# A change to a kernel

A Trainium2 kernel in raw Bass. Each change is traced through the code before it is run; then its result is given, and at the end why.

## The inputs

From the reference program:

~~~python
kernel_name = 'mk_decoder_postln_d2_seqx_r8_d99d10'
~~~

The reference program's inputs, by name, type and shape:

~~~text
x: float32 [64, 128, 128]
ctx_1024: float32 [64, 77, 128]
fside_BxSxS2_0: float32 [64, 128, 77]
mask_BxSxS2_ik1: int32 [64, 128, 77]
L0_attn_fw_Win: float32 [128, 512]
L0_attn_fw_convw: float32 [256, 4]
L0_attn_fw_convb: float32 [256]
L0_attn_fw_Wx: float32 [256, 40]
L0_attn_fw_Wdt: float32 [8, 256]
L0_attn_fw_bdt: float32 [256]
L0_attn_fw_Alog: float32 [256, 16]
L0_attn_fw_D: float32 [256]
L0_attn_fw_Wout: float32 [256, 128]
L0_attn_bw_Win: float32 [128, 512]
L0_attn_bw_convw: float32 [256, 4]
L0_attn_bw_convb: float32 [256]
L0_attn_bw_Wx: float32 [256, 40]
L0_attn_bw_Wdt: float32 [8, 256]
L0_attn_bw_bdt: float32 [256]
L0_attn_bw_Alog: float32 [256, 16]
L0_attn_bw_D: float32 [256]
L0_attn_bw_Wout: float32 [256, 128]
L0_attn_fwn_w: float32 [128]
L0_attn_fwn_b: float32 [128]
L0_attn_fin_w: float32 [128]
L0_attn_fin_b: float32 [128]
L0_attn_ff_W1: float32 [128, 256]
L0_attn_ff_b1: float32 [256]
L0_attn_ff_W2: float32 [256, 128]
L0_attn_ff_b2: float32 [128]
L0_xattn_wq_k: float32 [128, 128]
L0_xattn_wq_b: float32 [128]
L0_xattn_wk_k: float32 [128, 128]
L0_xattn_wk_b: float32 [128]
L0_xattn_wv_k: float32 [128, 128]
L0_xattn_wv_b: float32 [128]
L0_xattn_wo_k: float32 [128, 128]
L0_xattn_wo_b: float32 [128]
L0_ffn_ln1_g: float32 [128]
L0_ffn_ln1_b: float32 [128]
L0_ffn_ln2_g: float32 [128]
L0_ffn_ln2_b: float32 [128]
L0_ffn_wq: float32 [128, 128]
L0_ffn_bq: float32 [128]
L0_ffn_wk: float32 [128, 128]
L0_ffn_bk: float32 [128]
L0_ffn_wv: float32 [128, 128]
L0_ffn_bv: float32 [128]
L0_ffn_wo: float32 [128, 128]
L0_ffn_bo: float32 [128]
L0_ffn_gate_w: float32 [128, 8]
L0_ffn_gate_b: float32 [8]
L0_ffn_w1: float32 [8, 128, 512]
L0_ffn_b1: float32 [8, 512]
L0_ffn_w2: float32 [8, 512, 128]
L0_ffn_b2: float32 [8, 128]
L1_attn_Wq: float32 [128, 128]
L1_attn_Wk: float32 [128, 128]
L1_attn_Wv: float32 [128, 128]
L1_attn_Wo: float32 [128, 128]
L1_attn_qn_w: float32 [8]
L1_attn_kn_w: float32 [8]
L1_xattn_wq_w: float32 [128, 128]
L1_xattn_wq_b: float32 [128]
L1_xattn_wk_w: float32 [128, 128]
L1_xattn_wk_b: float32 [128]
L1_xattn_wv_w: float32 [128, 128]
L1_xattn_wv_b: float32 [128]
L1_xattn_wo_w: float32 [128, 128]
L1_xattn_wo_b: float32 [128]
L1_ffn_clip_x: float32 [1]
L1_ffn_clip_down: float32 [1]
L1_ffn_w_gate: float32 [352, 128]
L1_ffn_w_up: float32 [352, 128]
L1_ffn_w_down: float32 [128, 352]
~~~

## The kernel

This version passes the check below. Parts that the changes do not touch are left out, as marked.

~~~python
from contextlib import ExitStack
import numpy as np
import concourse.bass as bass
from concourse import mybir
F32 = mybir.dt.float32
BF16 = mybir.dt.bfloat16
I32 = mybir.dt.int32
ALU = mybir.AluOpType
ACT = mybir.ActivationFunctionType
AX = mybir.AxisListType
P = 128
B, S, D = 64, 128, 128
S2 = 77
H, DH = 16, 8
GB = 4
NG = B // GB
# ... lines 17 to 20 left out
        self.sem, self.per = sem, per
    def at(self, t, j=0):
        v = t * self.per + j
        return max(v, 0) if isinstance(v, int) else v
class Chain:
    def __init__(self, sem):
        self.sem, self.base, self.n = sem, 0, 0
# ... lines 28 to 45 left out
    body(eng, chain, turns - 1)
    chain.start(base + chain.n)
    tail(eng, chain)
def attention(nc, const, banks, tag, x_in, x_out, wq, wk, wv, wo, scale, bq=None, bk=None, bv=None, bo=None,
              ctx=None, mask=None, gate=None, ln=None, rms=None, normed=True):
    sk = S if ctx is None else S2
    kt = GB * sk
    PARTS, ROWS = 3, 6 * DH
    K_TIMES = (3, 2, 1)
    VC, VT = 16, 32
    VW = H // 2 * VC
    TURNS = NG // 2
# ... lines 58 to 73 stand in the diff
    nu = {u: n for n, u in enumerate(uses)}
# ... lines 75 to 80 stand in the diff
        def sem(name, per=1):
            return Count(nc.alloc_semaphore(f"{tag}_{name}"), per)
        dram_q = nc.dram_tensor(f"{tag}_q_parts", (2, PARTS, P, GT), BF16, kind="Internal").ap()
        dram_k = nc.dram_tensor(f"{tag}_k_parts", (2, sum(K_TIMES), P, kt), BF16, kind="Internal").ap()
        w = sb("w", [P, 4, D])
        bqk = sb("bqk", [P, 2])
        bvb = sb("bvb", [P, D])
        bor = sb("bor", [1, D])
        lnw = sb("lnw", [P, 2, D])
        xp = sb("xp", [P, 2, GB, D])
        xr = sb("xr", [P, 2, GB, D])
        cx = sb("cx", [P, GB, D]) if ctx is not None else None
        mi = sb("mi", [P, GB, S2], I32) if mask is not None else None
        neg = sb("neg", [P, 2, GB, S2]) if mask is not None else None
        gp = sb("gp", [P, 2, GB, S2]) if gate is not None else None
        xn = sb("xn", [P, GB, D]) if ln is not None else None
        xT = sb("xT", [P, GT])
        cT = sb("cT", [P, kt]) if ctx is not None else xT
        qf = sb("qf", [P, 2, GT])
        qr = sb("qr", [P, 2, GT])
        qp = sb("qp", [P, 2, PARTS, GT], BF16)
        qtok = sb("qtok", [P, 2, GB, D]) if rms else None
        sq = sb("sq", [P, 2, GB * D]) if rms else None
        ms = sb("ms", [P, 3, 2, GB * H]) if rms else None
        eps = sb("eps", [P, 1]) if rms else None
        Qs = sb("Qs", [P, 2, H, GT], BF16)
        Ks = sb("Ks", [P, 2, H, kt], BF16)
        vS = sb("vS", [P, 2, GB, D])
        vB = sb("vB", [P, 2, H, VT])
        sm = sb("sm", [P, 2, H, S2]) if mask is not None else None
        den = sb("den", [P, 8, H]) if gate is not None else None
        nm = sb("nm", [P, 2, 3, H])
        nmp = sb("nmp", [P, 2, PARTS, H], BF16)
        nmT = sb("nmT", [P, 2, S], BF16)
        pT = sb("pT", [P, 2, H, S])
        ou = sb("ou", [P, 2, S])
        rden = sb("rden", [P, H])
        on = sb("on", [P, D])
        oT = sb("oT", [P, S])
        r = sb("r", [P, 2, D])
        stat = sb("stat", [P, 2, 8])
        var = sb("var", [P, 2, 2])
        lst = sb("lst", [P, GB, 8]) if ln is not None else None
        lvar = sb("lvar", [P, 2, GB]) if ln is not None else None
        s_w = sem("weights"); s_setup = sem("setup"); s_zero = sem("zeroed"); s_xp = sem("x_loaded"); s_xr = [sem(f"residual_loaded{l}", 16) for l in range(2)]
        s_xpfree = sem("x_used"); s_pb = sem("proj_written", NU); s_pf = sem("proj_evacuated", NU)
        s_hi = sem("hi_ready", 2); s_r1 = sem("rest1_ready", 2)
        s_mid = sem("mid_ready", 2); s_lo = sem("lo_ready", 2)
        s_ps = sem("parts_stored", 16 * (PARTS + 1)); s_stk = sem("stack_loaded", 16 * (PARTS + 1))
        s_ln = sem("front_var", 1); s_lp = sem("front_pow", 1); s_xn = sem("front_norm", 1)
        s_neg = sem("neg_ready"); s_sq = sem("squares", 2); s_ms = sem("sums_of_squares", 2); s_rt = sem("roots"); s_qn = sem("qk_normed", 2)
        s_S = sem("scores", 4); s_Sf = sem("scores_used", 4); s_nmp = sem("max_parts"); s_T = sem("max_transposed")
        s_nmT = sem("max_rows"); s_st = sem("shifted", 4); s_e = sem("exp", 4)
        s_gp = [sem(f"gate_loaded{l}", 16) for l in range(2)]; s_tw = sem("weights_turned", 4); s_ev = sem("weights_copied", 4)
        s_mx = sem("row_maxima", 4) if mask is not None else None
        s_pg = sem("gated", 4); s_vb = sem("values_spread"); s_pv = sem("pv", 4); s_ou = sem("pv_evacuated")
        s_ot = sem("out_turned"); s_on = sem("out_normed"); s_o2 = sem("out_turned_back"); s_oT = sem("oT")
        s_y = sem("y"); s_r = sem("residual"); s_v = sem("var"); s_pw = sem("pow"); s_xo = sem("x_done") if normed else s_r
        s_store = sem("stored"); s_bq = sem("q_bias_scaled"); s_dve = nc.alloc_semaphore(f"{tag}_dve_done")
        s_pool = nc.alloc_semaphore(f"{tag}_pool_chain")
        s_step = nc.alloc_semaphore(f"{tag}_passed")
        s_use = s_st if gate is None else s_S
        bankS, bankT, bankO, bankP, bankM, bankY = banks[0:2], banks[2:4], banks[4], banks[5], banks[6], banks[7]
        bankMb = bankM.bitcast(BF16)
        NZ = 2 + (gate is None) + (sk < P)
        NW = sum(1 for t in (bq, bk, bv, bo) if t is not None) + 4 + (2 if ln is not None else 0) + (2 if rms else 0)
# ... lines 147 to 155 left out
        def _(sp):
# ... lines 157 to 164 left out
            if rms:
                for j, t in enumerate(rms):
# ... lines 167 to 171 left out
            if ln is not None:
                for j, t in enumerate(ln):
                    load_w(lnw[:, j, :], t.rearrange("(a d) -> a d", a=1).to_broadcast([P, D]))
            def load_x(g, par):
                sp.wait_ge(s_xpfree.sem, s_xpfree.at(g))
                sp.sem_inc(s_step, 1)
                sp.dma_start(xp[:, par], x_g[g]).then_inc(s_xp.sem, 16)
                if ctx is not None:
                    sp.dma_start(cx[0:S2], ctx.rearrange("(g b) t d -> g t b d", b=GB)[g]).then_inc(s_xp.sem, 16)
                if mask is not None:
                    sp.dma_start(mi[:], mask.rearrange("(g b) t d -> g t b d", b=GB)[g]).then_inc(s_xp.sem, 16)
            def load_gate(g, par):
                if gate is not None:
# ... lines 185 to 196 stand in the diff
                at = 0
# ... lines 198 to 203 stand in the diff
                for parts in K_TIMES:
                    fill(Qs[at * DH:(at + parts) * DH, par], dram_q[par, 0:parts])
                    at += parts
                fill(Ks[0:ROWS, par], dram_k[par])
            def residual(g, par):
                sp.wait_ge(s_store.sem, s_store.at((g - 1) * 16))
                sp.sem_inc(s_step, 1)
                sp.dma_start(xr[:, par], x_g[g]).then_inc(s_xr[par].sem, 16)
            def store(g, par):
                sp.wait_ge(s_xo.sem, s_xo.at((g + 1) * GB))
                sp.sem_inc(s_step, 1)
                sp.dma_start(o_g[g], xr[:, par]).then_inc(s_store.sem, 16)
# ... lines 216 to 234 stand in the diff
            turn(TURNS - 1, last=True)
            for l in range(2):
                store(NG - 2 + l, l)
            sp.wait_ge(s_store.sem, NG * 16)
        @block.tensor
        def _(pe):
            pe.wait_ge(s_w.sem, 16 * NW)
            def use(g, u):
                pe.wait_ge(s_pf.sem, s_pf.at(g, nu[u]))
            def done(ins):
                ins.then_inc(s_pb.sem, 1)
            def prep(u, g, par):
                use(g, u)
                if u == "x":
                    if ln is not None:
                        pe.wait_ge(s_xn.sem, s_xn.at(g + 1))
                    else:
                        pe.wait_ge(s_xp.sem, (g + 1) * 16 * LOADS)
                    for b in range(GB):
                        src = xn[:, b, :] if ln is not None else xp[:, par, b, :]
                        ins = pe.transpose(bankP[:, b * S:(b + 1) * S], src, ident[:])
                if u == "c":
                    for b in range(GB):
                        ins = pe.transpose(bankP[:, b * S2:(b + 1) * S2], cx[0:S2, b, :], ident[0:S2, 0:S2])
                if u == "q":
                    ins = pe.matmul(bankP[:], w[:, 0, :], xT[:], start=True, stop=True)
                if u == "k":
                    ins = pe.matmul(bankP[:, 0:kt], w[:, 1, :], cT[:], start=True, stop=True)
                if u in ("qt", "kt"):
                    for b in range(GB):
                        ins = pe.matmul(bankP[:, b * S:(b + 1) * S], xT[:, b * S:(b + 1) * S], w[:, 0 if u == "qt" else 1, :],
                                        start=True, stop=True)
                if u in ("qn", "kn"):
                    t = 0 if u == "qn" else 1
                    pe.wait_ge(s_qn.sem, s_qn.at(g, t + 1))
                    for b in range(GB):
                        ins = pe.transpose(bankP[:, b * S:(b + 1) * S], qtok[:, t, b, :], ident[:])
                if u == "v":
                    for b in range(GB):
                        ins = pe.matmul(bankP[0:sk, b * D:(b + 1) * D], cT[:, b * sk:(b + 1) * sk], w[:, 2, :],
                                        start=True, stop=True)
                done(ins)
            def scores(i, lb, c):
                b, l, q = 8 * i + lb, lb // GB, lb % GB
                if c == 0 and q == 0:
                    pe.wait_ge(s_stk.sem, s_stk.at(2 * i + l + 1))
                pe.wait_ge(s_Sf.sem, s_Sf.at(b, c + 1 - 2))
                for h in range(4):
                    hh = 4 * c + h
                    ins = pe.matmul(bankS[c % 2][:, h * sk:(h + 1) * sk], Qs[:, l, hh, q * S:(q + 1) * S],
                                    Ks[:, l, hh, q * sk:(q + 1) * sk], start=True, stop=True)
                ins.then_inc(s_S.sem, 1)
            def turn_max(b, lb):
                pe.wait_ge(s_nmp.sem, s_nmp.at(b + 1))
                pe.wait_ge(s_r.sem, s_r.at(b - 3))
                pe.sem_inc(s_step, 1)
                pe.transpose(bankMb[0:PARTS * H, 0:S], nmp[:, lb % 2].rearrange("p a h -> p (a h)"),
                             identb[:]).then_inc(s_T.sem, 1)
            def shifted(b, lb, c):
                l, q = lb // GB, lb % GB
# ... lines 295 to 309 left out
            def values(b, lb, c):
# ... lines 311 to 313 left out
                if gate is not None:
# ... lines 315 to 332 left out
            def out(b):
                pe.wait_ge(s_oT.sem, s_oT.at(b + 1))
                pe.wait_ge(s_r.sem, s_r.at(b))
                if gate is None:
# ... lines 337 to 341 left out
            def step(i, lb, c, live):
# ... lines 343 to 345 left out
                if gate is not None:
                    if live(1):
                        turn_weights(b - 1, (lb - 1) % 8, c)
                elif c == 0:
                    if live(2):
                        shifted(b - 2, (lb - 2) % 8, 3)
                    if live(1):
                        turn_max(b - 1, (lb - 1) % 8)
                elif live(1):
                    shifted(b - 1, (lb - 1) % 8, c - 1)
                if live(2):
                    values(b - 2, (lb - 2) % 8, c)
                if c == 1 and live(3):
                    turn_out(b - 3)
                if c == out_at and live(4):
                    out(b - 4)
# ... lines 362 to 378 stand in the diff
                turn(i)
            turn(TURNS - 1, last=True)
            for k in range(TAIL):
                for c in range(4):
                    step(TURNS, k, c, lambda n: k < n)
        @block.scalar
        def _(act):
            act.wait_ge(s_w.sem, 16 * NW)
            if rms or bq is not None:
                act.activation(bqk[:, 0:1], bqk[:, 0:1], ACT.Copy, scale=scale).then_inc(s_bq.sem, 1)
                act.wait_ge(s_bq.sem, 1)
# ... lines 390 to 392 left out
            def prep(u, g, par):
                if u == "x":
                    evac(g, "x", xT[:], bankP[:])
                if u == "c":
                    evac(g, "c", cT[:], bankP[:, 0:kt])
                if u in ("qt", "kt"):
                    t = 0 if u == "qt" else 1
                    act.wait_ge(s_pb.sem, s_pb.at(g, nu[u] + 1))
                    act.wait_ge(s_ms.sem, s_ms.at(g - 1, t + 1))
                    act.activation(sq[:, t, :], bankP[:], ACT.Square).then_inc(s_sq.sem, 1)
                    act.wait_ge(s_pf.sem, s_pf.at(g - 1, nu["qn" if t == 0 else "kn"] + 1))
                    evac(g, u, qtok[:, t].rearrange("p b d -> p (b d)"), bankP[:])
                if u in ("q", "k", "qn", "kn"):
                    t = 0 if u[0] == "q" else 1
                    n, bias = ((GT, bq), (kt, bk))[t]
                    act.wait_ge(s_lo.sem, s_lo.at(g - 1, t + 1))
                    k = {"scale": scale} if t == 0 else {}
                    if rms:
                        k = {"scale": bqk[:, t:t + 1]}
                    elif bias is not None:
                        k["bias"] = bqk[:, t:t + 1]
                    evac(g, u, qf[:, t, 0:n], bankP[:, 0:n], **k)
            def root(g):
                act.wait_ge(s_ms.sem, s_ms.at(g + 1))
                act.wait_ge(s_qn.sem, s_qn.at(g))
                act.activation(ms[:, 1], ms[:, 0], ACT.Sqrt, scale=1.0 / DH, bias=eps[:]).then_inc(s_rt.sem, 1)
# ... lines 419 to 431 left out
            def step(i, lb, c, live):
# ... lines 433 to 437 left out
                if gate is not None:
                    if c == 0 and live(1):
                        exp_rows(b - 1, (lb - 1) % 8, 3)
                    if c > 0 and live(0):
                        exp_rows(b, lb, c - 1)
                else:
                    if c == 0 and live(2):
                        exp(b - 2, (lb - 2) % 8, 3)
                    if c > 0 and live(1):
                        exp(b - 1, (lb - 1) % 8, c - 1)
                if c == 0 and live(4):
                    act.wait_ge(s_o2.sem, s_o2.at(b - 4 + 1))
# ... lines 450 to 473 stand in the diff
            turn(TURNS - 1, last=True)
            for k in range(TAIL):
                for c in range(4):
                    step(TURNS, k, c, lambda n: k < n)
        @block.vector
        def _(dve):
            dve.memset(Ks[:], 0.0).then_inc(s_zero.sem, 1)
            if gate is None:
                dve.memset(nmT[:], 0.0).then_inc(s_zero.sem, 1)
            if sk < P:
                dve.memset(pT[:], 0.0).then_inc(s_zero.sem, 1)
# ... lines 485 to 516 left out
            def squares(v, ch, g, t):
                v.wait_ge(s_sq.sem, s_sq.at(g, t + 1))
                v.wait_ge(s_rt.sem, s_rt.at(g))
                v.tensor_reduce(ms[:, 0, t, :].rearrange("p (b h) -> p b h", h=H),
                                sq[:, t, :].rearrange("p (b d h) -> p b h d", d=DH, h=H), AX.X, ALU.add).then_inc(s_ms.sem, 1)
            def rms_norm(v, ch, g):
                v.wait_ge(s_rt.sem, s_rt.at(g + 1))
                v.reciprocal(ms[:, 2], ms[:, 1]).then_inc(ch.sem, 1)
                v.wait_ge(ch.sem, ch.next())
                for t in range(2):
                    v.wait_ge(s_pf.sem, s_pf.at(g, nu["qt" if t == 0 else "kt"] + 1))
                    q4 = qtok[:, t].rearrange("p b (d h) -> p b d h", d=DH)
                    v.tensor_tensor(q4, q4, ms[:, 2, t, :].rearrange("p (b h) -> p b h", h=H).unsqueeze(2).to_broadcast([P, GB, DH, H]), ALU.mult).then_inc(s_qn.sem, 1)
            def high(v, ch, g, t):
                n = (GT, kt)[t]
                v.wait_ge(s_ps.sem, s_ps.at(g))
                v.wait_ge(s_pf.sem, s_pf.at(g, nu[(Q, K)[t]] + 1))
                v.tensor_copy(qp[:, t, 0, 0:n], qf[:, t, 0:n]).then_inc(s_hi.sem, 1)
            def middle(v, ch, g, t):
                n = (GT, kt)[t]
# ... lines 537 to 543 left out
                    ins = v.tensor_tensor(vS[0:sk, par], src, bvb[0:sk, :].unsqueeze(1).to_broadcast([sk, GB, D]), ALU.add)
                else:
                    ins = v.tensor_copy(vS[0:sk, par], src)
                ins.then_inc(s_pf.sem, 1)
            work = [(slot["v"] + later["v"], value_rows), (part_slot[0] + later["high"], lambda v, ch, g, par: high(v, ch, g, 0)),
                    (part_slot[1] + later["high"], lambda v, ch, g, par: high(v, ch, g, 1)),
                    (part_slot[0] + later["middle"], lambda v, ch, g, par: middle(v, ch, g, 0)),
                    (part_slot[1] + later["middle"], lambda v, ch, g, par: middle(v, ch, g, 1))]
            if ln is not None:
                work += [(norm_at[0], front_stats), (norm_at[1], front_norm)]
            if mask is not None:
                work += [(1, masks)]
# ... lines 556 to 562 stand in the diff
                v.wait_ge(s_S.sem, s_S.at(b, c + 1))
                if c == 0 and gate is None:
                    v.wait_ge(s_T.sem, s_T.at(b - 1))
                src = bankS[c % 2][:, 0:4 * sk].rearrange("p (h k) -> p h k", h=4)
                if mask is not None:
                    hs = slice(4 * c, 4 * c + 4)
                    if c == 0:
                        v.wait_ge(s_tw.sem, s_tw.at(b - 1))
                    v.tensor_tensor(sm[:, p, hs, :], src, neg[:, l, q, :].unsqueeze(1).to_broadcast([P, 4, S2]),
                                    ALU.add).then_inc(s_Sf.sem, 1)
                    v.wait_ge(s_Sf.sem, s_Sf.at(b, c + 1))
                    v.tensor_reduce(nm[:, p, 0, hs], sm[:, p, hs, :], AX.X, ALU.max, negate=True).then_inc(s_mx.sem, 1)
# ... lines 575 to 586 left out
            def maxima_rows(v, ch, b, lm):
                v.wait_ge(s_T.sem, s_T.at(b + 1))
                v.wait_ge(s_st.sem, s_st.at(b - 1))
                v.tensor_copy(nmT[0:PARTS * H, lm % 2, :], bankMb[0:PARTS * H, 0:S]).then_inc(s_nmT.sem, 1)
# ... lines 591 to 594 left out
            def weighted(v, ch, b, lm):
# ... lines 596 to 598 left out
                if gate is not None:
                    v.wait_ge(s_e.sem, s_e.at(b + 1))
                v.reciprocal(rden[:], o[:, :, DH] if gate is None else den[:, lm, :].rearrange("p (a u j) -> p a j u", a=2, u=2)).then_inc(ch.sem, 1)
                v.wait_ge(ch.sem, ch.next())
                v.tensor_tensor(heads(on[:]), o[:, :, 0:DH], rden[:].unsqueeze(2).to_broadcast([P, H, DH]),
# ... lines 604 to 622 left out
            def norm(v, ch, b, lm):
# ... lines 624 to 626 left out
            def step(v, ch, i, lb, c, live):
                b = 8 * i + lb
                if live(0):
                    maximum(v, ch, b, lb, c)
                    if c == 3 and gate is None:
                        split_maxima(v, ch, b, lb)
                if c == 0 and live(1) and gate is None:
                    maxima_rows(v, ch, b - 1, (lb - 1) % 8)
                if gate is not None:
                    if c == 0 and live(2):
                        weights_copied(v, ch, b - 2, (lb - 2) % 8, 3)
                    if c > 0 and live(1):
                        weights_copied(v, ch, b - 1, (lb - 1) % 8, c - 1)
                if c == 1 and normed and live(5):
                    norm(v, ch, b - 5, (lb - 5) % 8)
                if c == 2 and live(3):
                    weighted(v, ch, b - 3, (lb - 3) % 8)
# ... lines 644 to 660 stand in the diff
                        step(v, ch, TURNS, k, c, lambda n: k < n)
            of_seq = (4 if gate is None else 1) + (2 if normed else 0)
            of_group = (4 if ln is not None else 0) + (1 if rms else 0)
            looped(dve, s_dve, TURNS, 8 * of_seq + 2 * of_group, prologue, turn, tail)
        @block.gpsimd
        def _(pool):
            ins = pool.memset(vB[:], 0.0)
            ins.then_inc(s_pool, 1)
            pool.wait_ge(s_pool, 1)
            n = 1
            if gate is None:
                for p in range(2):
                    for half in range(2):
                        for u in range(2):
                            pool.memset(columns(vB[:, p], half, u, DH, 1), 1.0).then_inc(s_pool, 1)
                            n += 1
            if rms:
# ... lines 678 to 683 left out
            def front(g):
                if ln is not None:
# ... lines 686 to 688 left out
                else:
                    pool.wait_ge(s_pb.sem, s_pb.at(g, nu[turned] + 1))
                    if mask is not None:
                        pool.wait_ge(s_neg.sem, s_neg.at(g + 1))
                    pool.sem_inc(s_xpfree.sem, 1)
            def rest1(g, t):
                n = (GT, kt)[t]
                pool.wait_ge(s_hi.sem, s_hi.at(g, t + 1))
                pool.wait_ge(s_lo.sem, s_lo.at(g - 1, t + 1))
                pool.tensor_tensor(qr[:, t, 0:n], qf[:, t, 0:n], qp[:, t, 0, 0:n], ALU.subtract).then_inc(s_r1.sem, 1)
            def low(g, t):
                n = (GT, kt)[t]
                pool.wait_ge(s_mid.sem, s_mid.at(g, t + 1))
                pool.wait_ge(s_ps.sem, s_ps.at(g))
# ... lines 703 to 709 stand in the diff
            def spread(i, b, lm):
                l, q, p = lm // GB, lm % GB, lm % 2
                if q == 0:
                    g = 2 * i + l
                    pool.wait_ge(s_pf.sem, s_pf.at(g, nu["v"] + 1))
                pool.wait_ge(s_pv.sem, s_pv.at(b - 1))
                pool.sem_inc(s_step, 1)
                src = vS[0:sk, l, q, :].rearrange("p (a j u d) -> p a u j d", a=2, u=2, d=DH)
                for half in range(2):
                    for u in range(2):
                        ins = pool.tensor_copy(columns(vB[0:sk, p], half, u, 0, DH), src[:, half, u])
# ... lines 721 to 727 left out
            def step(i, lb, c, live):
                b = 8 * i + lb
                if gate is not None:
                    if c < 2 and live(1):
                        gated(b - 1, (lb - 1) % 8, c + 2, None)
                    if c >= 2 and live(0):
                        gated(b, lb, c - 2, (i + 1) * 16)
                if c == 1 and live(1):
                    spread(i if lb else i - 1, b - 1, (lb - 1) % 8)
                if c == 0 and normed and live(5):
                    lm = (lb - 5) % 8
                    pool.wait_ge(s_v.sem, s_v.at(b - 5 + 1))
                    pool.wait_ge(s_xo.sem, s_xo.at(b - 5 - 1))
                    pool.tensor_tensor(var[:, lm % 2, 1:2], var[:, lm % 2, 0:1], half_pow[:, 0:1], ALU.pow).then_inc(s_pw.sem, 1)
            def turn(i, first=False, last=False):
# ... lines 743 to 754 stand in the diff
            turn(TURNS - 1, last=True)
            for k in range(TAIL):
                for c in range(4):
                    step(TURNS, k, c, lambda n: k < n)
def experts(nc, const, banks, x, x1, y, a):
    E, F = 8, 512
    FT = F // P
    TURNS = NG // 2
    LOADS = 4
    TILES = B * S // P
    SORTED = TILES + E
# ... lines 766 to 771 left out
    with ExitStack() as st:
        def sb(name, shape, dt=F32):
            return st.enter_context(nc.sbuf_tensor(f"moe_{name}", shape, dt))
        def sem(name, per=1):
            return Count(nc.alloc_semaphore(f"moe_{name}"), per)
# ... lines 777 to 795 left out
        nv = sb("norm", [P, 2, 2, GB])
# ... lines 797 to 901 left out
        def _(pe):
            pe.wait_ge(s_set.sem, 1)
            pe.wait_ge(s_wf.sem, 16 * NWF)
            def front(g, l):
# ... lines 906 to 918 left out
            front(0, 0)
            front(1, 1)
            logits(0, 0)
            def turn_front(i):
                for l in range(2):
                    front(2 * i + l, l)
# ... lines 925 to 966 left out
            def turn(i, last=False):
                for l in range(2):
                    q = 2 * i + l
                    for j in range(GB):
                        if j + 1 < GB:
                            mids(q, l, j + 1)
                        elif not (last and l):
# ... lines 974 to 984 left out
        def _(act):
# ... lines 986 to 989 left out
            def front(g, l):
# ... lines 991 to 1025 left out
            front(0, 0)
            front(1, 1)
            copied(0, 0)
            with act.Fori(1, TURNS) as i:
                for l in range(2):
                    front(2 * i + l, l)
# ... lines 1032 to 1052 left out
        def _(dve):
# ... lines 1054 to 1068 left out
            def front(i, l):
# ... lines 1070 to 1172 left out
            for l in range(2):
                front(0, l)
            with dve.Fori(1, TURNS) as i:
                for l in range(2):
                    front(i, l)
# ... lines 1178 to 1197 left out
        def _(pool):
# ... lines 1199 to 1208 left out
            then(pool.affine_select(out=below[:], in_=below[:], compare_op=ALU.is_gt, fill=0.0, base=0,
# ... lines 1210 to 1265 left out
def mamba(nc, const, banks, x, y, a):
# ... lines 1267 to 1333 left out
    with ExitStack() as st:
        def sb(name, shape, dt=F32):
            return st.enter_context(nc.sbuf_tensor(f"m_{name}", shape, dt))
        def sem(name, per=1):
            return Count(nc.alloc_semaphore(f"m_{name}"), per)
# ... lines 1339 to 1386 left out
        s_u = sem("u"); s_tz = [sem(f"tanh_gate{c}") for c in range(NC)]; s_sz = sem("gate", 2); s_xd = sem("xd")
# ... lines 1388 to 1480 left out
        def _(pe):
# ... lines 1482 to 1562 left out
            def unit(g, l, d):
                n = 2 * g + d
                begins = not (isinstance(g, int) and n == 0)
                for k in range(SL):
# ... lines 1567 to 1570 left out
                    elif begins:
# ... lines 1572 to 1589 left out
        def _(act):
# ... lines 1591 to 1603 left out
            def prep(at, n, d, what):
# ... lines 1605 to 1662 left out
            def forward(at, g, l, what):
# ... lines 1664 to 1676 left out
                elif what == "f":
# ... lines 1678 to 1690 left out
            def work(at, what, g, l, d):
                if what == "o":
                    output(at, g if d else g - 1, 1 - d)
                elif what == "o_norm":
                    normed(nrm[:, 1 - d], nrm[:, 1 - d], 0, 2 * g + d - 1).then_inc(s_nrm.sem, 1)
                elif what in FF or what[:2] == "f_":
                    forward(at, g - 1, 1 - l, what)
                else:
                    prep(at, 2 * g + d + 1, 1 - d, what)
            def unit(g, l, d):
                for k in range(SL):
                    decay(2 * g + d, d, k)
                    for what in side(ACT_AT, g, d, k):
                        work(lambda name: use(g, d, name), what, g, l, d)
# ... lines 1705 to 1708 left out
            for what in ("xT", "c1", "c0", "z0", "z1", "xd", "move", "dt0", "dt1", "exp", "log"):
                prep(use_first, 0, 0, what)
            schedule(turn)(act)
            for d, names in ((0, ("o", "o_norm", "yT", "m0", "m1")), (1, ("f", "f_norm", "f_out"))):
                for what in names:
                    work(lambda name: use(NG, d, name), what, NG, 0, d)
        @block.vector
        def _(dve):
            def prep(v, ch, at, n, d, what):
                if what == "u":
                    v.wait_ge(s_cc.sem, s_cc.at(n + 1))
                    v.wait_ge(s_pf[6].sem, s_pf[6].at(at("c1")[1] + 1))
                    v.wait_ge(s_pf[7].sem, s_pf[7].at(at("c0")[1] + 1))
                    v.wait_ge(s_yd.sem, s_yd.at(n - 1))
                    v.scalar_tensor_tensor(u[:, d], tu[:], 1.0, cc[:], ALU.add, ALU.mult).then_inc(s_u.sem, 1)
                if what in ("z0", "z1"):
                    c = int(what[1])
                    k, m = at(what)
                    v.wait_ge(s_tz[c].sem, s_tz[c].at(n + 1))
                    v.wait_ge(s_yz.sem, s_yz.at(n - 1))
                    v.scalar_tensor_tensor(sz[:, d, c, :], tz[:, c, :], 1.0, banks[k], ALU.add, ALU.mult).then_inc(ch.sem, 1)
                    v.wait_ge(ch.sem, ch.next())
                    v.sem_inc(s_pf[k].sem, 1)
                    v.sem_inc(s_sz.sem, 1)
                if what == "split":
                    v.wait_ge(s_xd.sem, s_xd.at(n + 1))
                    v.wait_ge(s_Csh.sem, s_Csh.at(n))
                    v.wait_ge(s_C.sem, s_C.at(n - 1))
                    c = slice(CROW, CROW + NS)
                    v.tensor_copy(ch_hi[c, :], xd[c, :]).then_inc(s_hi.sem, 1)
                    v.wait_ge(s_hi.sem, s_hi.at(n + 1))
                    v.tensor_tensor(ch_r[c, :], xd[c, :], ch_hi[c, :], ALU.subtract).then_inc(ch.sem, 1)
                    v.wait_ge(ch.sem, ch.next())
                    v.tensor_copy(ch_mid[c, :], ch_r[c, :]).then_inc(s_mid.sem, 1)
                    v.wait_ge(s_mid.sem, s_mid.at(n + 1))
                    v.tensor_tensor(Cs[c, d, :], ch_r[c, :], ch_mid[c, :], ALU.subtract).then_inc(s_Cs.sem, 1)
                if what == "e":
                    v.wait_ge(s_w1.sem, s_w1.at(n + 1))
                    v.scalar_tensor_tensor(cc[:], tu[:], 1.0, cc[:], ALU.subtract, ALU.subtract).then_inc(s_e.sem, 1)
                if what == "dtu":
                    v.wait_ge(s_dr.sem, s_dr.at(n + 1))
                    v.wait_ge(s_dB.sem, s_dB.at(n - 1))
                    v.tensor_tensor(dtu[:, d], dt[:, d], u[:, d], ALU.mult).then_inc(s_dtu.sem, 1)
# ... lines 1752 to 1797 left out
            def prologue(v, ch):
# ... lines 1799 to 1809 left out
                for what in ("u", "z0", "z1", "split", "e", "dtu"):
                    prep(v, ch, use_first, 0, 0, what)
            def work(v, ch, at, what, i, g, l, d):
                if what in LAST:
                    post(v, ch, at, 2 * g + d - 1, g if d else g - 1, 1 - d, what)
                elif what[:2] == "f_":
                    forward(v, ch, at, g - 1, 1 - l, what, i if l else i - 1)
                else:
                    prep(v, ch, at, 2 * g + d + 1, 1 - d, what)
            def unit(v, ch, i, g, l, d):
                n = 2 * g + d
                for k in range(SL):
# ... lines 1822 to 1824 left out
                    elif not (isinstance(g, int) and n == 0):
                        times_C(v, n - 1, SL - 1)
                    for what in side(DVE_AT, g, d, k):
                        work(v, ch, lambda name: use(g, d, name), what, i, g, l, d)
# ... lines 1829 to 1832 left out
            def tail(v, ch):
                times_C(v, 2 * NG - 1, SL - 1)
                for d, names in ((0, ("y", "o_stats")), (1, ("f_stats", "f_affine"))):
                    for what in names:
                        work(v, ch, lambda name: use(NG, d, name), what, TURNS, NG, 0, d)
# ... lines 1838 to 1840 left out
        def _(pool):
# ... lines 1842 to 1851 left out
            then(pool.affine_select(out=flip[:], in_=flip[:], compare_op=ALU.not_equal, fill=1.0, base=-(P - 1),
                                    pattern=[[1, P]], channel_multiplier=1))
            then(pool.memset(selC[:], 0.0))
            for part in range(3):
                then(pool.affine_select(out=selC[:], in_=selC[:], compare_op=ALU.not_equal, fill=1.0, base=-32 * part,
# ... lines 1857 to 1860 left out
            def prep(n, d, what):
                if what == "dt":
                    pool.wait_ge(s_ln.sem, s_ln.at(n + 1))
                    pool.wait_ge(s_dA.sem, s_dA.at(n - 1))
                    pool.tensor_tensor(tu[:], tu[:], cc[:], ALU.subtract).then_inc(s_d1.sem, 1)
                    pool.wait_ge(s_d1.sem, s_d1.at(n + 1))
                    pool.tensor_tensor(dt[:, d], tu[:], tz[:], ALU.add).then_inc(s_dr.sem, 1)
                if what == "far":
                    pool.wait_ge(s_dtu.sem, s_dtu.at(n + 1))
                    pool.sem_inc(s_step, 1)
                    pool.memset(dt[:, d].rearrange("p c (b t) -> p (c b) t", t=S)[:, :, 0:1], FAR).then_inc(s_dt.sem, 1)
# ... lines 1872 to 1886 left out
            def work(what, g, d):
# ... lines 1888 to 1890 left out
                elif what == "o_pow":
                    power(0, n - 1)
                elif what == "f_pow":
                    power(1, g - 1)
                elif what == "out_pow":
                    power(2, g - 1)
                else:
                    prep(n + 1, 1 - d, what)
            def unit(g, d):
                for k in range(SL):
                    inputs(2 * g + d, g, d, k)
                    for what in side(POOL_AT, g, d, k):
                        work(what, g, d)
# ... lines 1904 to 1907 left out
            for what in ("dt", "far"):
                prep(0, 0, what)
            schedule(turn)(pool)
            for d, names in ((0, ("gated", "o_pow")), (1, ("f_pow", "out_pow"))):
                for what in names:
                    work(what, NG, d)
def quantized(nc, const, banks, x, y, a):
    I = 352
    IC = 3
# ... lines 1917 to 1922 left out
    with ExitStack() as st:
        def sb(name, shape, dt=F32):
            return st.enter_context(nc.sbuf_tensor(f"q_{name}", shape, dt))
        def sem(name, per=1):
            return Count(nc.alloc_semaphore(f"q_{name}"), per)
# ... lines 1928 to 1945 left out
        kt = sb("kt", [P, IC])
# ... lines 1947 to 2001 left out
        def _(pe):
# ... lines 2003 to 2019 left out
            def turned(g):
# ... lines 2021 to 2032 left out
            def turn(i, last=False):
                for l in range(2):
                    g = 2 * i + l
                    gate_up(g, l)
                    if not (last and l):
                        turned(g + 1)
            turned(0)
# ... lines 2040 to 2061 left out
        def _(act):
# ... lines 2063 to 2078 left out
            def tanh(g):
                for c in range(IC):
                    act.wait_ge(s_gu.sem, s_gu.at(g, c + 1))
                    act.wait_ge(s_h.sem, s_h.at(g - 1, c + 1))
                    act.activation(th[:, c, :], banks[2 + 2 * c], ACT.Tanh, scale=kt[:, c:c + 1]).then_inc(s_th.sem, 1)
# ... lines 2084 to 2119 left out
        def _(dve):
# ... lines 2121 to 2140 left out
            def prologue(v, ch):
# ... lines 2142 to 2170 left out
                v.tensor_scalar(kt[:], wscale[:, 0:IC], scl[:, 0:1], 0.5, ALU.mult, ALU.mult).then_inc(ch.sem, 1)
# ... lines 2172 to 2174 left out
                v.tensor_tensor(kk[:], kk[:], kt[:], ALU.mult).then_inc(s_k.sem, 1)
# ... lines 2176 to 2264 left out
def constants(nc, st, banks):
# ... lines 2266 to 2271 left out
    with nc.Block() as block:
        @block.gpsimd
        def _(pool):
# ... lines 2275 to 2280 left out
            pool.affine_select(out=ident[:], in_=ident[:], compare_op=ALU.not_equal, fill=1.0, base=0,
                               pattern=[[-1, P]], channel_multiplier=1).then_inc(s, 1)
            pool.affine_select(out=identb[:], in_=identb[:], compare_op=ALU.not_equal, fill=1.0, base=0,
                               pattern=[[-1, P]], channel_multiplier=1).then_inc(s, 1)
            for part in range(3):
                pool.affine_select(out=sel[:], in_=sel[:], compare_op=ALU.not_equal, fill=1.0, base=-part * H,
# ... lines 2287 to 2289 left out
def build(nc, a, out, stages="MXFNYQ"):
# ... lines 2291 to 2295 left out
    def cross0(x, y):
        attention(nc, const, banks, "x0", x, y, *of("L0_xattn_", "wq_k", "wk_k", "wv_k", "wo_k"), root8,
                  *of("L0_xattn_", "wq_b", "wk_b", "wv_b", "wo_b"), ctx=a["ctx_1024"], mask=a["mask_BxSxS2_ik1"],
                  gate=a["fside_BxSxS2_0"])
    def front_attention(x, y):
        attention(nc, const, banks, "f0", x, y, *of("L0_ffn_", "wq", "wk", "wv", "wo"), root8,
                  *of("L0_ffn_", "bq", "bk", "bv", "bo"), ln=of("L0_ffn_", "ln1_g", "ln1_b"), normed=False)
    def attention1(x, y):
        attention(nc, const, banks, "a1", x, y, *of("L1_attn_", "Wq", "Wk", "Wv", "Wo"), DH ** -0.5,
                  rms=of("L1_attn_", "qn_w", "kn_w"))
# ... lines 2306 to 2334 left out
def kernel(**inputs):
# ... lines 2336 to 2339 left out
    for name, value in inputs.items():
# ... lines 2341 to 2345 left out
        if name in BY_WIDTH:
            v = v.reshape(-1, H, DH)[:, HEADS].swapaxes(1, 2).reshape(v.shape)
# ... lines 2348 to 2357 left out
~~~

## The check

Each version is built for the chip and then run in the instruction-level simulator with its race detector on. The run must end, and the outputs must be finite and agree with the reference within bounds. A version can fail by a data race, a semaphore race, a deadlock, NaN or inf, wrong values, a read of memory that it has not written, or a refusal by the build. The simulator fills memory that was never written with NaN and refuses most reads of bytes that still belong to an earlier tile.

## Change 1, to the kernel above

~~~diff
--- before.py
+++ after.py
@@ -58,16 +58,14 @@
     TAIL = 6
     ident, identb, ones_row, sel = const["ident"], const["identb"], const["ones_row"], const["sel"]
     half_pow = const["half_pow"]
-    norm_at = (0, 1)
+    norm_at = (-8, -7)
     if rms:
-        slot = {"x": 0, "qt": 1, "kt": 2, "v": 3, "qn": 5, "kn": 6}
-        later = {"v": 0, "high": 0, "middle": 1, "squares": 0, "root": 0, "norm": 1}
+        slot = {"x": -8, "qt": -7, "kt": -6, "qn": -3, "kn": -2, "v": 3}
+        later = {"v": 1, "high": 0, "middle": 1, "squares": 0, "root": 1, "norm": 2}
     elif ln is not None:
-        slot, later = {"x": 3, "q": 4, "k": 5, "v": 7}, {"v": 6, "high": 1, "middle": 2}
-    elif gate is not None:
-        slot, later = {"x": 2, "c": 5, "q": 4, "k": 6, "v": 7}, {"v": 5, "high": 1, "middle": 2}
+        slot, later = {"x": -5, "q": -4, "k": -3, "v": 3}, {"v": 3, "high": 1, "middle": 2}
     else:
-        slot, later = {"x": 2, "c": 5, "q": 4, "k": 6, "v": 7}, {"v": 3, "high": 1, "middle": 3}
+        slot, later = {"x": -7, "q": -5, "c": -4, "k": -3, "v": 3}, {"v": 3, "high": 1, "middle": 2}
     out_at = 3 if ctx is None else 2
     uses = sorted(slot, key=lambda u: slot[u])
     NU = len(uses)
@@ -75,6 +73,9 @@
     Q, K = ("qn", "kn") if rms else ("q", "k")
     part_slot = (slot[Q], slot[K])
     LOADS = 1 + (ctx is not None) + (mask is not None)
+    def due(z, now, i, l, last):
+        g = 2 * i + l + (1 if z >= 0 else 2)
+        return now == z % 16 and not (last and g >= NG), g, (1 - l if z >= 0 else l)
     with ExitStack() as st:
         def sb(name, shape, dt=F32):
             return st.enter_context(nc.sbuf_tensor(f"{tag}_{name}", shape, dt))
@@ -185,12 +186,9 @@
                     sp.wait_ge(s_pg.sem, s_pg.at((g - 1) * GB))
                     sp.sem_inc(s_step, 1)
                     sp.dma_start(gp[:, par], gate.rearrange("(g b) t d -> g t b d", b=GB)[g]).then_inc(s_gp[par].sem, 16)
-            def stack(g, par):
+            def save_parts(g, par):
                 def save(dst, src):
                     sp.dma_start(dst.rearrange("a p t -> p a t"), src).then_inc(s_ps.sem, 16)
-                def fill(stack_rows, parts):
-                    sp.dma_start(stack_rows.rearrange("p h t -> p (h t)"),
-                                 parts.rearrange("a (d h) t -> (a d) (h t)", d=DH)).then_inc(s_stk.sem, 16)
                 sp.wait_ge(s_lo.sem, s_lo.at(g, 1))
                 save(dram_q[par], qp[:, 0])
                 sp.wait_ge(s_lo.sem, s_lo.at(g, 2))
@@ -198,6 +196,10 @@
                 for part, times in enumerate(K_TIMES):
                     save(dram_k[par, at:at + times], qp[:, 1, part:part + 1, 0:kt].to_broadcast([P, times, kt]))
                     at += times
+            def fill_stack(g, par):
+                def fill(stack_rows, parts):
+                    sp.dma_start(stack_rows.rearrange("p h t -> p (h t)"),
+                                 parts.rearrange("a (d h) t -> (a d) (h t)", d=DH)).then_inc(s_stk.sem, 16)
                 sp.wait_ge(s_ps.sem, s_ps.at(g + 1))
                 sp.wait_ge(s_use.sem, s_use.at((g - 1) * GB))
                 at = 0
@@ -216,19 +218,22 @@
             def turn(i, first=False, last=False):
                 for l in range(2):
                     g = 2 * i + l
+                    if not last:
+                        load_x(g + 2, l)
+                    if not (last and l):
+                        save_parts(g + 1, 1 - l)
                     if not first:
                         store(g - 2, l)
+                    if not (last and l):
+                        load_gate(g + 1, 1 - l)
+                        fill_stack(g + 1, 1 - l)
                     residual(g, l)
-                    if not (last and l):
-                        stack(g + 1, 1 - l)
-                        load_gate(g + 1, 1 - l)
-                    if not last:
-                        load_x(g + 2, l)
             load_x(0, 0)
+            load_x(1, 1)
+            load_gate(0, 0)
+            save_parts(0, 0)
             sp.wait_ge(s_zero.sem, NZ)
-            stack(0, 0)
-            load_gate(0, 0)
-            load_x(1, 1)
+            fill_stack(0, 0)
             turn(0, first=True)
             with sp.Fori(1, TURNS - 1) as i:
                 turn(i)
@@ -362,17 +367,19 @@
                 if c == 3 and live(3):
                     turn_back(b - 3)
             def slots(i, lb, c, last):
-                l, z = lb // GB, 4 * (lb % GB) + c
                 for u in uses:
-                    if z == slot[u] and not (last and l):
-                        prep(u, 2 * i + l + 1, 1 - l)
+                    now, g, par = due(slot[u], 4 * (lb % GB) + c, i, lb // GB, last)
+                    if now:
+                        prep(u, g, par)
             def turn(i, first=False, last=False):
                 for lb in range(8):
                     for c in range(4):
                         step(i, lb, c, lambda k: not (first and lb < k))
                         slots(i, lb, c, last)
-            for u in uses:
-                prep(u, 0, 0)
+            for g in range(2):
+                for u in uses:
+                    if g == 0 or slot[u] < 0:
+                        prep(u, g, g)
             pe.wait_ge(s_zero.sem, NZ)
             turn(0, first=True)
             with pe.Fori(1, TURNS - 1) as i:
@@ -450,24 +457,25 @@
                     act.wait_ge(s_y.sem, s_y.at(b - 4))
                     act.activation(oT[:], bankY[:, 0:S], ACT.Copy).then_inc(s_oT.sem, 1)
             def slots(i, lb, c, last):
-                l, z = lb // GB, 4 * (lb % GB) + c
-                if last and l:
-                    return
                 for u in uses:
-                    if u != "v" and z == slot[u]:
-                        prep(u, 2 * i + l + 1, 1 - l)
-                if rms and z == slot["v"] + later["root"]:
-                    root(2 * i + l + 1)
+                    now, g, par = due(slot[u], 4 * (lb % GB) + c, i, lb // GB, last)
+                    if u != "v" and now:
+                        prep(u, g, par)
+                if rms:
+                    now, g, par = due(slot["kt"] + later["root"], 4 * (lb % GB) + c, i, lb // GB, last)
+                    if now:
+                        root(g)
             def turn(i, first=False, last=False):
                 for lb in range(8):
                     for c in range(4):
                         step(i, lb, c, lambda k: not (first and lb < k))
                         slots(i, lb, c, last)
-            for u in uses:
-                if rms and u == "qn":
-                    root(0)
-                if u != "v":
-                    prep(u, 0, 0)
+            for g in range(2):
+                for u in uses:
+                    if rms and u == "qn":
+                        root(g)
+                    if u != "v" and (g == 0 or slot[u] < 0):
+                        prep(u, g, g)
             turn(0, first=True)
             with act.Fori(1, TURNS - 1) as i:
                 turn(i)
@@ -556,7 +564,7 @@
             if rms:
                 work += [(slot["qt"] + later["squares"], lambda v, ch, g, par: squares(v, ch, g, 0)),
                          (slot["kt"] + later["squares"], lambda v, ch, g, par: squares(v, ch, g, 1)),
-                         (slot["v"] + later["norm"], lambda v, ch, g, par: rms_norm(v, ch, g))]
+                         (slot["kt"] + later["norm"], lambda v, ch, g, par: rms_norm(v, ch, g))]
             work.sort(key=lambda z: z[0])
             def maximum(v, ch, b, lb, c):
                 l, q, p = lb // GB, lb % GB, lb % 2
@@ -644,17 +652,19 @@
                 if c == 3 and live(4):
                     add_residual(v, ch, b - 4, (lb - 4) % 8, (i + (lb - 4) // 8 + 1) * 16)
             def prologue(v, ch):
-                for z, f in work:
-                    f(v, ch, 0, 0)
+                for g in range(2):
+                    for z, f in work:
+                        if g == 0 or z < 0:
+                            f(v, ch, g, g)
             def turn(v, ch, i):
                 first, last = isinstance(i, int) and i == 0, isinstance(i, int) and i == TURNS - 1
                 for lb in range(8):
                     for c in range(4):
                         step(v, ch, i, lb, c, lambda k: not (first and lb < k))
-                        l = lb // GB
                         for z, f in work:
-                            if z == 4 * (lb % GB) + c and not (last and l):
-                                f(v, ch, 2 * i + l + 1, 1 - l)
+                            now, g, par = due(z, 4 * (lb % GB) + c, i, lb // GB, last)
+                            if now:
+                                f(v, ch, g, par)
             def tail(v, ch):
                 for k in range(TAIL):
                     for c in range(4):
@@ -703,7 +713,7 @@
                 pool.wait_ge(s_r1.sem, s_r1.at(g, t + 1))
                 pool.tensor_tensor(qp[:, t, 2, 0:n], qr[:, t, 0:n], qp[:, t, 1, 0:n], ALU.subtract).then_inc(s_lo.sem, 1)
             turned = "c" if ctx is not None else "x"
-            work = [(norm_at[0] + 1 if ln is not None else slot[turned] + 1, front),
+            work = [(norm_at[0] + 1 if ln is not None else 2 if mask is not None else slot[turned] + 1, front),
                     (part_slot[0] + later["high"], lambda g: rest1(g, 0)), (part_slot[1] + later["high"], lambda g: rest1(g, 1)),
                     (part_slot[0] + later["middle"], lambda g: low(g, 0)), (part_slot[1] + later["middle"], lambda g: low(g, 1))]
             work.sort(key=lambda z: z[0])
@@ -743,12 +753,14 @@
                 for lb in range(8):
                     for c in range(4):
                         step(i, lb, c, lambda k: not (first and lb < k))
-                        l = lb // GB
                         for z, f in work:
-                            if z == 4 * (lb % GB) + c and not (last and l):
-                                f(2 * i + l + 1)
-            for z, f in work:
-                f(0)
+                            now, g, par = due(z, 4 * (lb % GB) + c, i, lb // GB, last)
+                            if now:
+                                f(g)
+            for g in range(2):
+                for z, f in work:
+                    if g == 0 or z < 0:
+                        f(g)
             turn(0, first=True)
             with pool.Fori(1, TURNS - 1) as i:
                 turn(i)
~~~

### Trace

1. Hunks in order.
 - Slot tables: projection slots become negative, `v` is at 3, `norm_at` is (-8, -7), and the gate branch goes.
 - `due` is added: z >= 0 means group g+1, z < 0 means group g+2 with parity l.
 - SP: `stack` splits into `save_parts` (s_lo, s_ps, dram_q/dram_k) and `fill_stack` (s_ps, s_use, s_stk, Qs/Ks). The turn and the prologue are reordered.
 - PE, ACT, DVE, Pool: slots go through `due`, and the prologue also runs group 1's negative items.
 - rms: root and norm are keyed to `kt`. Pool `front` sits at 2 with a mask.

2. Does `due` visit each group once, and in bank order? With the plain slots, x=-7, q=-5, c=-4, k=-3 map to z=9, 11, 12, 13, and v=3 stays. Prologue: group 0 runs x q c k v and group 1 runs x q c k. Turn 0, l=0: z=3 gives v(1), z=9..13 gives x..k(2). l=1: v(2), then x..k(3). A middle trip i gives v(2i+1), x(2i+2) and so on. Last trip, NG=16: l=0 gives v(15) and skips group 16; l=1 skips everything. The sequence is x q c k v per group, which matches `uses` sorted by slot, so `s_pf.at(g, nu[u])` counts correctly. With `i` a register, `last` is False and `g >= NG` is never evaluated.

3. Is xT or cT overwritten early? x(g+2) at z=9 follows v(g+1) at z=3 on PE. The evacuation of x waits on `s_pb`, and the Trainium skill (TensorE page) states that matmuls complete in program order, so v(g+1) has finished reading. The same holds for c and cT. bankP is handed over by `use`, which waits for the preceding evacuation, so its accesses do not meet.

4. Prologue deadlock? SP runs load_x(0), then load_x(1), which waits `s_xpfree` >= 1. With a mask, Pool group 0 runs rest1, low, rest1, low, then front(0) at z=2, which waits `s_neg` >= 1. DVE group 0 sorts to high(-4), middle(-3), high(-2), middle(-1), masks(1), value_rows(6); high(0) waits `s_ps.at(0)`=0. None needs SP beyond load_x(0). Then save_parts(0) makes s_ps 64, which high(1) waits for in the prologue. That save comes before the `s_zero` wait, and the memsets open the DVE stream. No cycle.

5. Steady-state deadlock? high(g+2) at DVE z=12 waits `s_ps.at(g+2)`, produced by save_parts(g+1) early in SP turn g. In front of it stands load_x(g+2), waiting `s_xpfree` >= g+2: front(g+1), or front_norm(g+1) for ln. With a mask that is Pool group g, z=2; for ln it is slot -7 and for rms -7, both in group g-1. The end of SP turn g-1 waits only on group g-1 progress: store(g-3), load_gate(g) where there is a gate, fill_stack(g) with `s_use.at((g-1)*GB)`, residual(g-1). Pool at z=2 in group g needs stack and gate of g, both issued in turn g-1. The waits point backward.

6. Does save_parts(g+1) overwrite DRAM that fill_stack(g-1) is still reading? Same parity, and the printed SP code has no direct wait on s_stk. `sp.wait_ge(s_lo.sem, s_lo.at(g, 1))` with group g+1 depends on low(g+1), on the q evacuation, on PE q(g+1) at group g-1, z>=11. PE earlier passed `s_stk.at(g)` at group g-1, z=0, i.e. fill(g-1) complete. For G=2: q(2) runs in group 0 after `s_stk` reached 64. Ordered.

7. Can fill_stack(g+1) increment `s_stk` while PE still waits for group g's count? The Trainium skill (DMA page) warns that two transfers in flight on one semaphore can fill each other's count. The s_lo chain now proves only that group g-1's wait passed, so another edge is needed.
 - gate None: s_use is s_st at 16g, whose last increment belongs to shifted(4g-1, 3), issued at b=4g+1, c=0, after PE's wait at b=4g. Closed.
 - gate: s_S at 16g covers only sequence 4g-1, so it does not close it. But load_x(g+2) waits front(g+1), at Pool z=2 after step c=2, which runs `gated(b, lb, c - 2, ...)` on sequence 4g; its exponentials need scores of 4g.
 - Last turn has no load_x. There store(g-2) needs s_xo at 4g-4, set by norm(4g-5) on DVE at b=4g, c=1, after `maximum` waited `s_S.at(4g, 2)`. So PE is past the wait. In turn 0, where store is missing, load_x(2) and load_x(3) do the work. Closed everywhere.

8. Single cx and mi: load_x(g+2) waits front(g+1), which waits the c transpose and `s_neg.at(g+2)`; both readers are done. The xp wait is stricter than two buffers need. x(g+2) at z=9 comes after the load at about z=2.

9. rms order: squares -7, -6; root -5; rms_norm -4; qn -3; kn -2; v 3. PE qn waits `s_qn` from DVE one slot earlier. qt(g+1)'s evacuation waits for qn(g) evacuated, so qtok is free. ms rows are guarded by s_rt and s_qn through root and squares. At -2 the stable sort puts high(1) before middle(0), and rest1(1) before low(0) on Pool; neither waits for the later one.

10. qf, qr, qp: q(g+2) waits `s_lo.at(g+1, ...)`; high and low wait `s_ps.at(g+2)`. Previous reads, the DMA included, are finished. value_rows moves to z=6 (z=4 for rms), while spread of group g-1's last sequence runs at Pool z=1. The wait in value_rows before writing vS is left out; rms formerly ran it at z=3, so no printed line speaks against it.

11. DVE chain: each non-final turn still holds two groups' chained operations, matching `2 * of_group`; the prologue holds a second group's front. Most of `looped` is left out; the printed end reads `base + chain.n`, a counted base.

12. residual(g) still follows store(g-2) and waits `s_store.at((g-1)*16)`; its use is at group g+1, z=3. load_gate(g+1) needs gated(4g-1, 3) at Pool z=1, met in time.

13. Weighing: no cycle, race or wrong group was found. The riskiest new access is fill_stack(g+1)'s increment of s_stk in the gated attention, closed by load_x's wait on front(g+1) at z=2 and, in the last turn, by store's s_xo wait. Remaining doubt lies in the left-out waits of value_rows and front_norm. The forecast is a pass.

Verdict before the run: it passes the check (chance of passing: 83 in 100).

### Result

The version failed with a semaphore race.

~~~text
SemaphoreRace: SP (I-15424) increments semaphore 115:f0_stack_loaded from 64 to 80 and is not ordered after PE (I-15625)'s wait for it >= 64, which can be met by SP (I-15409) (incremented it to 16), SP (I-15410) (incremented it to 32), SP (I-15411) (incremented it to 48), SP (I-15412) (incremented it to 64) and also by SP (I-15410) (incremented it to 32), SP (I-15411) (incremented it to 48), SP (I-15412) (incremented it to 64) and this update: on hardware the wait may pass after either.
~~~

## Trying a fix

The message names `s_stk` in `f0`. PE (I-15625) waits for 64, `s_stk.at(1)`, meant for the four fills of `fill_stack(0)`, I-15409 to I-15412. I-15424, the first fill of `fill_stack(1)`, raises 64 to 80. Its guard `s_use.at((g - 1) * GB)` is zero at g=1. PE's new prologue loop, `for g in range(2):`, projects group 1 before turn 0, so `s_lo` and `s_ps` no longer imply that wait. `load_x(2)` needs only `front(1)`, or for ln `front_norm(1)`, which without a mask also runs in the prologue; thus step 7's turn-0 claim fails, for rms too. While both groups share one `s_stk`, a repair must order each fill after either PE's wait or its counted increments. Having SP wait for `s_stk.at(g)` inside `fill_stack` does the latter for every group and variant.

~~~diff
--- before.py
+++ after.py
@@ -202,4 +202,5 @@
                                  parts.rearrange("a (d h) t -> (a d) (h t)", d=DH)).then_inc(s_stk.sem, 16)
                 sp.wait_ge(s_ps.sem, s_ps.at(g + 1))
+                sp.wait_ge(s_stk.sem, s_stk.at(g))
                 sp.wait_ge(s_use.sem, s_use.at((g - 1) * GB))
                 at = 0
~~~

Before fill g, SP now waits for 64g, exactly the completed fills of earlier groups, so no fill of a later group can supply part of PE's count. The awaited DMAs are already issued and depend on nothing later, so no deadlock arises; group 0 waits for zero. Counts and space do not change. A pass is likely; the remaining doubt is a second fault in left-out waits around `value_rows`, `front_norm` or the rms chain that this race hid. Chance of passing: 83 in 100.

The patched version passed the check.

The pass confirms that this race is gone in every form the check builds, though the version was not run on a chip. The added wait cures the fault: PE's count can no longer be filled by a later group. It makes SP wait until the earlier fills have landed. A wait placed only before the first turn's fill would also close the reported trip.

## Why change 1 failed

An increment that a wait did not count but that could help meet it in place of a counted one is safe only when it is ordered after that wait or after the increments it counted. The rule is in the message; the Trainium skill's DMA page reports stale data on trn2 when in-flight DMAs share a semaphore. In the passing kernel q(1) ran at z=4, after PE's wait. On a chip this was not run.

The trace in hindsight. Step 7 asked the right question and closed it wrongly. "gate None: s_use is s_st at 16g, whose last increment belongs to shifted(4g-1, 3)" was stated for every g. At g=0 there is no `shifted(-1, 3)`, so the edge holds only from g=1 on.

"In turn 0, where store is missing, load_x(2) and load_x(3) do the work" assumed the masked case, where `front(1)` sits at z=2 of group 0. Step 5 had already placed the `front` of ln and rms at -7, which for group 1 is the prologue. `load_x(3, 1)` is issued in the l=1 pass, after `fill_stack(1, 1)`, so it cannot order it. The step's conclusion "Closed everywhere." was therefore false.

Step 13 then named the gated attention as the riskiest case, while the fault lay in the ungated form. Substituting g=0 in the printed waits for each form would have shown this.

To carry over. When work moves into a prologue and two in-flight DMA fills share one semaphore, recheck the first fill after the prologue in each configuration: a threshold of 0, or one met by prologue increments, orders nothing after the consumer's first wait. Such a fill is still safe if it is ordered after the increments that this wait counted, as the added wait on `s_stk` does.
